# A change to a kernel

A Trainium2 kernel in raw Bass. Each change is traced through the code before it is run; then its result is given, and at the end why.

## The inputs

From the reference program:

~~~python
kernel_name = 'mk_gps_d1_gnn_r32_79edb9'
~~~

The reference program's inputs, by name, type and shape:

~~~text
x: float32 [3125, 256]
src: int32 [53125]
dst: int32 [53125]
L0_gnn_W: float32 [256, 256]
L0_gnn_b: float32 [256]
L0_gnn_gamma: float32 [256]
L0_gnn_beta: float32 [256]
L0_mix_w_qkv: float32 [256, 768]
L0_mix_b_qkv: float32 [768]
L0_mix_norm_g: float32 [256]
L0_mix_norm_b: float32 [256]
L0_mix_w_fc1: float32 [256, 768]
L0_mix_b_fc1: float32 [768]
L0_mix_w_fc2: float32 [768, 256]
L0_mix_b_fc2: float32 [256]
L0_ffn_Wr: float32 [256, 8]
L0_ffn_br: float32 [8]
L0_ffn_ln_g: float32 [8, 256]
L0_ffn_ln_b: float32 [8, 256]
L0_ffn_W1: float32 [8, 256, 1024]
L0_ffn_b1: float32 [8, 1024]
L0_ffn_W2: float32 [8, 1024, 256]
L0_ffn_b2: float32 [8, 256]
~~~

## The kernel

This version passes the check below. Parts that the changes do not touch are left out, as marked.

~~~python
from contextlib import ExitStack, contextmanager
import concourse.bass as bass
from concourse import mybir
F32 = mybir.dt.float32
BF16 = mybir.dt.bfloat16
F16 = mybir.dt.float16
I32 = mybir.dt.int32
U32 = mybir.dt.uint32
ALU = mybir.AluOpType
ACT = mybir.ActivationFunctionType
AX_X = mybir.AxisListType.X
RMAX = bass.bass_isa.ReduceOp.max
P = 128
EPS = 1e-5
CHUNK = 5
GT = 8
UP = 256.0
PARTS = ((0, 0), (0, 1), (1, 0))
SLOTS = 4
def held(eng, passed, sem, value):
    eng.wait_ge(sem, value)
    if not isinstance(value, int):
        eng.sem_inc(passed, 1)
class Chain:
    def __init__(self, eng, sem, passed):
        self.eng, self.sem, self.passed = eng, sem, passed
        self.base = 0
        self.n = 0
    def __call__(self, ins):
        ins.then_inc(self.sem, 1)
        self.n += 1
        held(self.eng, self.passed, self.sem, self.base + self.n)
    @contextmanager
    def loop(self, trips, per):
        start = self.n
        with self.eng.Fori(0, trips) as i:
            self.base, self.n = i * per + start, 0
            yield i
            assert self.n == per, (self.n, per)
        self.base, self.n = 0, start + trips * per
def gps_layer(nc, x, src, dst, gW, gb, ggamma, gbeta, wqkv, bqkv, ng, nb, wfc1, bfc1, wfc2, bfc2,
              Wr, br, lng, lnb, W1, b1, W2, b2, out):
    N, D = x.shape
    NE = src.shape[0]
    E, _, H = W1.shape
    HID = wfc1.shape[1]
    K = D // P
    KM = HID // P
    KH = H // P
    T = -(-N // P)
    LAST = N - (T - 1) * P
    NC = T // CHUNK
    G = -(-NE // (P * GT))
    EG = P * GT
    EL = NE - (G - 1) * EG
    EROW, EREM = EL // GT, EL % GT
    HI = 32
    PAD_DST = P * HI + P - 1
    TOPK = 2
    HD = 64
    SCALE = float(HD) ** -0.5
    W = TOPK * N // P + E
    WC = K * H + KH * D
    EARLY = 1
    assert T == NC * CHUNK and D == K * P and 2 * T + 2 == G and G % SLOTS == 0 and G // 2 == T + 1
    table = nc.dram_tensor("h_table", (T * P, D), F32).ap()
    slots = nc.dram_tensor("slot_rows", ((W + 1) * P, D), F32).ap()
    yrows = nc.dram_tensor("expert_rows", (W * P, D), F32).ap()
    with ExitStack() as ctx:
        ctx.enter_context(nc.allow_non_contiguous_dma("index lists of eight edges a partition"))
        def sb(name, shape, dt=F32):
            return ctx.enter_context(nc.sbuf_tensor(name, shape, dt))
        def sem(name):
            return ctx.enter_context(nc.semaphore(name))
        wall = sb("wall", [P, E * WC])
# ... lines 76 to 78 left out
        def room(cols):
            a = cursor[0]
            cursor[0] += cols
            assert cursor[0] <= E * WC
            return wall[:, a:a + cols]
        ring = room(SLOTS * GT * D).rearrange("p (s c) -> p s c", s=SLOTS * GT)
        hot = [room(GT // 2 * P).rearrange("p (j n) -> p j n", j=GT // 2) for _ in range(2)]
        hot_lo = [room(GT * P // 2).bitcast(BF16).rearrange("p (j n) -> p j n", j=GT) for _ in range(2)]
# ... lines 87 to 101 left out
        hn_s = room(D)
        hnT_f = room(D)
        hnT = [room(D // 2).bitcast(F16) for _ in range(2)]
        h1_f = room(HID)
        h1 = [room(HID // 2).bitcast(F16) for _ in range(2)]
        att = room(K * HD).rearrange("p (k n) -> p k n", k=K)
        atb = room(K * P).rearrange("p (k n) -> p k n", k=K)
        atT = room(K * P).rearrange("p (k n) -> p k n", k=K)
        dst_i = room(G * GT).bitcast(I32)
        tmp_i = room(G * GT).bitcast(I32)
        hi_f = room(G * GT)
        NV = 2 * K + KM + K + 2 * E * K + E * KH
        vrow = room(P)
        VNG, VNB, VF1, VBQ, VLG, VLB, VB1 = 0, K, 2 * K, 2 * K + KM, 3 * K + KM, 3 * K + KM + E * K, 3 * K + KM + 2 * E * K
        vcol = sb("vcol", [P, NV])
        bqkv_s = room(3 * D)
        bfc2_s = room(D)
# ... lines 119 to 121 left out
        ident = sb("ident", [P, P])
        iota_i = room(P).bitcast(I32)
        iotap_i = sb("iotap_i", [P, 1], I32)
        iota_f = sb("iota_f", [P, P])
        iota_b = sb("iota_b", [P, P], BF16)
        iotap = sb("iotap", [P, 1])
        before = sb("before", [P, P])
        ones = sb("ones", [P, P])
        zeros = room(512)
        gb_b = sb("gb_b", [P, D])
        gg_b = sb("gg_b", [P, D])
        gbe_b = sb("gbe_b", [P, D])
        wr_s = sb("wr_s", [P, K, E])
        br_s = sb("br_s", [1, E])
        src_i = room(G * GT).bitcast(I32)
        lo_f = room(G * GT).rearrange("p (g j) -> p g j", j=GT)
        lo_b = room(G * GT // 2).bitcast(BF16).rearrange("p (g j) -> p g j", j=GT)
        hi_b = room(G * GT // 2).bitcast(BF16).rearrange("p (g j) -> p g j", j=GT)
        dst_f = room(G * GT).rearrange("p (g j) -> p g j", j=GT)
        shifted = room(GT)
        idx_s = [sb(f"idx_s{k}", [P, GT], I32) for k in range(SLOTS)]
        gm = sb("gm", [P, 2, G])
        gall = sb("gall", [P, 2, G])
        blk_i = sb("blk_i", [P, G], I32)
        blk_f = sb("blk_f", [P, G])
        wide_f = sb("wide_f", [P, 1])
        wide_i = sb("wide_i", [P, 1], I32)
        mhi = sb("mhi", [P, G])
        mlo = sb("mlo", [P, G])
# ... lines 151 to 176 left out
        tl = sb("tl", [P, 4, E])
        tl_i = sb("tl_i", [P, E], I32)
        pos_i = sb("pos_i", [P, TOPK, T], I32)
        tile_f = sb("tile_f", [P, W + 1])
        tile_e = sb("tile_e", [P, W + 1], I32)
        acc_flat = acc[:, :, :].rearrange("p t d -> p (t d)")
        c2 = [0]
        def late(cols):
            a = c2[0]
            c2[0] += cols
            assert c2[0] <= (T + 1) * D
            return acc_flat[:, a:a + cols]
# ... lines 189 to 199 left out
        bank = [ctx.enter_context(nc.psum_tensor(f"bank{i}", [P, 512], F32)) for i in range(8)]
        w1e = wall[:, :].rearrange("p (e c) -> p e c", e=E)
        wpair = wall[:, :].bitcast(F16).rearrange("p (n h) -> p n h", h=2)
        NFC = (K * HID + KM * D) // 1024
        CC = 1024
        split_hi = [xre[:, 2 * b:2 * b + 2, :].rearrange("p u d -> p (u d)").bitcast(F16) for b in range(2)]
        passed = sem("passed")
# ... lines 207 to 215 left out
        late_in = sem("late_in")
# ... lines 217 to 242 left out
        sm_act = sem("attention_act")
        idx_ready = sem("idx_ready")
        gathered = [sem(f"gathered{k}") for k in range(SLOTS)]
        groups_ready = sem("groups_ready")
        hot_ready = sem("hot_ready")
        halves_summed = sem("halves_summed")
# ... lines 249 to 259 left out
        m1_added = sem("m1_added")
        hn_ready = sem("hn_ready")
        hnT_ps = sem("hnT_ps")
        hnT_ready = sem("hnT_ready")
        fc1_ps = sem("fc1_ps")
        fc1_act = sem("fc1_act")
        fc1_hi = sem("fc1_hi")
        fc1_lo = sem("fc1_lo")
        fc2_ps = sem("fc2_ps")
        mix_added = sem("mix_added")
        xre_in = sem("xre_in")
# ... lines 271 to 301 left out
        out_stored = sem("out_stored")
        NW = 5
        block = ctx.enter_context(nc.Block())
        @block.sync
        def _(sp):
            sp.wait_ge(cleared, 4)
            sp.dma_start(xn[:, 0:T - 1, :], x[0:(T - 1) * P, :].rearrange("(t p) d -> p t d", p=P)).then_inc(x_in, 16)
            sp.dma_start(xn[0:LAST, T - 1, :], x[(T - 1) * P:N, :]).then_inc(x_in, 16)
            for buf, vec in ((dst_i, dst), (src_i[:, :], src)):
                v = buf.rearrange("p (g j) -> p g j", j=GT)
                sp.dma_start(v[:, 0:G - 1, :], vec[0:(G - 1) * EG].rearrange("(g p j) -> p g j", p=P, j=GT)).then_inc(edges_in, 16)
                sp.dma_start(v[0:EROW, G - 1, :], vec[(G - 1) * EG:(G - 1) * EG + EROW * GT].rearrange("(p j) -> p j", j=GT)).then_inc(edges_in, 16)
                sp.dma_start(v[EROW:EROW + 1, G - 1, 0:EREM], vec[NE - EREM:NE].rearrange("(p j) -> p j", p=1)).then_inc(edges_in, 16)
            sp.dma_start(gW_s, gW.rearrange("(k p) n -> p k n", p=P)).then_inc(weights_in, 16)
            sp.dma_start(wqkv_s, wqkv.rearrange("(k p) n -> p k n", p=P)).then_inc(weights_in, 16)
            sp.dma_start(wfc1_s, wfc1.rearrange("(k p) n -> p k n", p=P)).then_inc(weights_in, 16)
            sp.dma_start(wfc2_s, wfc2.rearrange("(k p) n -> p k n", p=P)).then_inc(weights_in, 16)
            sp.dma_start(wr_s[:, :, :], Wr.rearrange("(k p) n -> p k n", p=P)).then_inc(weights_in, 16)
            def load_expert(e, done):
                sp.dma_start(w1e[:, e, 0:K * H].rearrange("p (k n) -> p k n", k=K),
                             W1[e].rearrange("(k p) n -> p k n", p=P)).then_inc(done, 16)
                sp.dma_start(w1e[:, e, K * H:WC].rearrange("p (k n) -> p k n", k=KH),
                             W2[e].rearrange("(k p) n -> p k n", p=P)).then_inc(done, 16)
            for e in range(EARLY):
                load_expert(e, early_in)
            sp.wait_ge(consts, 1)
            sp.dma_start(slots.rearrange("(w p) d -> p w d", p=P),
                         zeros[:, 0:D].unsqueeze(1).to_broadcast([P, W + 1, D])).then_inc(slots_zeroed, 16)
            for c in range(NC):
                sp.wait_ge(table_ready, c + 1)
                sp.dma_start(table[c * CHUNK * P:(c + 1) * CHUNK * P, :].rearrange("(t p) d -> p t d", p=P),
                             acc[:, c * CHUNK:(c + 1) * CHUNK, :]).then_inc(table_stored, 16)
            sp.wait_ge(aggregated, 1)
            sp.wait_ge(mix_added, T + 1)
            sp.wait_ge(slots_zeroed, 16)
            for e in range(EARLY, E):
                load_expert(e, late_in)
            for c in range(NC):
                if c:
                    sp.wait_ge(xre_used, c)
                a = c * CHUNK
                n = CHUNK if c < NC - 1 else CHUNK - 1
                sp.dma_start(xre[:, 0:n, :], x[a * P:(a + n) * P, :].rearrange("(t p) d -> p t d", p=P)).then_inc(xre_in, 16)
                if c == NC - 1:
                    sp.dma_start(xre[0:LAST, CHUNK - 1, :], x[(T - 1) * P:N, :]).then_inc(xre_in, 16)
            sp.wait_ge(rows_routed, 16 * TOPK * T)
            sp.sem_inc(xe_transposed, 1)
            with sp.Fori(0, W) as w:
                held(sp, passed, xe_transposed, w + 1)
                sp.dma_start(xe, slots[bass.ts(w, P), :]).then_inc(xe_in, 16)
                e = sp.value_load(tile_e[0:1, bass.ds(w, 1)], min_val=0, max_val=E - 1)
                held(sp, passed, y_ready, w + 1)
                sp.dma_start(b2t[:, w % 2, :], b2[e, :].partition_broadcast(P)).then_inc(bias_in, 16)
            sp.wait_ge(xe_transposed, W + 1)
            sp.dma_start(xe, slots[W * P:(W + 1) * P, :]).then_inc(xe_in, 16)
            for c in range(NC):
                a = c * CHUNK
                n = CHUNK if c < NC - 1 else CHUNK - 1
                sp.wait_ge(out_ready, c + 1)
                sp.dma_start(out[a * P:(a + n) * P, :].rearrange("(t p) d -> p t d", p=P), xn[:, a:a + n, :]).then_inc(out_stored, 16)
# ... lines 362 to 364 left out
        def _(pool):
            g = nc.gpsimd
            g.memset(xn[:, T - 1, :], 0.0).then_inc(cleared, 1)
            g.memset(dst_i[:, (G - 1) * GT:], PAD_DST).then_inc(cleared, 1)
            g.memset(src_i[:, (G - 1) * GT:], 0).then_inc(cleared, 1)
            g.memset(xre[:, CHUNK - 1, :], 0.0).then_inc(cleared, 1)
            g.iota(iota_i, pattern=[[1, P]], base=0, channel_multiplier=0).then_inc(iotas, 1)
            g.iota(iotap_i[:, :], pattern=[[0, 1]], base=0, channel_multiplier=1).then_inc(iotas, 1)
            g.memset(acc[:, T, :], 0.0).then_inc(cleared, 1)
            pool.wait_ge(extremes, 1)
            g.partition_all_reduce(gall[:, :, :].rearrange("p a g -> p (a g)"), gm[:, :, :].rearrange("p a g -> p (a g)"), P, RMAX).then_inc(extremes_all, 1)
            pool.sem_inc(halves_summed, 2 * SLOTS)
            pool.wait_ge(edges_in, 96)
            pool.wait_ge(table_stored, 16 * NC)
            with pool.Fori(0, G // SLOTS) as r:
                for k in range(SLOTS):
                    held(pool, passed, halves_summed, 2 * SLOTS * r + 2 * k + 2)
                    g.tensor_copy(idx_s[k][:, :], src_i[:, bass.ds((SLOTS * r + k) * GT, GT)]).then_inc(idx_ready, 1)
                    held(pool, passed, idx_ready, SLOTS * r + k + 1)
                    for j in range(GT):
                        g.indirect_dma_start(ring[:, k * GT + j, :], None, table,
                                             bass.IndirectOffsetOnAxis(ap=idx_s[k][:, j:j + 1].bitcast(U32), axis=0)).then_inc(gathered[k], 16)
                    if k >= 1:
                        pool.wait_ge(gathered[k - 1], (r + 1) * (16 * GT))
                        pool.sem_inc(groups_ready, 1)
                pool.wait_ge(gathered[SLOTS - 1], (r + 1) * (16 * GT))
                pool.sem_inc(groups_ready, 1)
            pool.wait_ge(windows_known, 1)
            wide = pool.value_load(wide_i[0:1, 0:1], min_val=0, max_val=1)
            with pool.If(wide):
                pool.wait_ge(groups_added, G + 1)
                g.dma_start(acc[:, 0:T, :], table.rearrange("(t p) d -> p t d", p=P)).then_inc(wide_reloaded, 16)
                pool.sem_inc(wide_summed, 1)
                with pool.Fori(0, G) as q:
                    held(pool, passed, wide_summed, q * T + 1)
                    g.tensor_copy(idx_s[0][:, :], src_i[:, bass.ds(q * GT, GT)]).then_inc(wide_idx, 1)
                    held(pool, passed, wide_idx, q + 1)
                    for j in range(GT):
                        g.indirect_dma_start(ring[:, j, :], None, table,
                                             bass.IndirectOffsetOnAxis(ap=idx_s[0][:, j:j + 1].bitcast(U32), axis=0)).then_inc(wide_gathered, 16)
            pool.wait_ge(pos_ready, 1)
            pool.wait_ge(slots_zeroed, 16)
            for t in range(T):
                n = P if t < T - 1 else LAST
                for j in range(TOPK):
                    g.indirect_dma_start(slots, bass.IndirectOffsetOnAxis(ap=pos_i[0:n, j, t:t + 1].bitcast(U32), axis=0),
                                         acc[0:n, t, :], None).then_inc(rows_routed, 16)
            with pool.Fori(0, W) as w:
                held(pool, passed, y_ready, w + (TOPK + 1))
                g.dma_start(yrows[bass.ts(w, P), :], ys).then_inc(y_stored, 16)
            pool.wait_ge(y_stored, 16 * W)
            for t in range(T):
                n = P if t < T - 1 else LAST
                for j, y in enumerate((y1, y2)):
                    g.indirect_dma_start(y[0:n, t, :], None, yrows,
                                         bass.IndirectOffsetOnAxis(ap=pos_i[0:n, j, t:t + 1].bitcast(U32), axis=0)).then_inc(picked[t // CHUNK], 16)
        @block.scalar
        def _(act):
            s = nc.scalar
            for r, n, vec in ((VNG, K, ng), (VNB, K, nb), (VF1, KM, bfc1), (VBQ, K, bqkv[0:D])):
                act.dma_start(vrow[r:r + n, :], vec.rearrange("(r p) -> r p", p=P)).then_inc(vrows_in, 16)
            for r, mat in ((VLG, lng), (VLB, lnb)):
# ... lines 427 to 430 left out
            act.dma_start(br_s[:, :], br.unsqueeze(0)).then_inc(rows_in, 16)
            for buf, vec in ((gb_b, gb), (gg_b, ggamma), (gbe_b, gbeta)):
                act.dma_start(buf[:, :], vec.partition_broadcast(P)).then_inc(bcast_in, 16)
            act.wait_ge(vcol_ps, 1)
            s.activation(vcol[:, :], bank[7][:, 0:NV], ACT.Copy).then_inc(vcol_ok, 1)
            act.wait_ge(wT_ps, 1)
            s.activation(gWT, bank[6][:, :].rearrange("p (k n) -> p k n", k=K), ACT.Copy).then_inc(wT_ok, 1)
            act.wait_ge(wT_ps, 2)
            s.activation(wqT, bank[7][:, :].rearrange("p (k n) -> p k n", k=K), ACT.Copy).then_inc(wT_ok, 1)
            for c in range(NC):
                act.wait_ge(var_ready, c + 1)
# ... lines 442 to 445 left out
            for c in range(NFC):
                a = slice(c * CC, (c + 1) * CC)
                if c:
                    act.wait_ge(fc_split, c)
                s.activation(wfc_hi[0], wfc[:, a], ACT.Copy, scale=UP).then_inc(fc_hi, 1)
                act.wait_ge(fc_lo, c + 1)
                s.activation(wfc_pair[:, a, 0], wfc_hi[0], ACT.Copy).then_inc(fc_split, 1)
            act.sem_inc(xs_used, 1)
            with act.Fori(0, T) as t:
                held(act, passed, xs_used, t + 1)
                s.activation(xs, xn[:, t, :], ACT.Copy).then_inc(xs_ready, 1)
                held(act, passed, xT_ps, t + 1)
                s.activation(xT_s, bank[2][:, 0:D].rearrange("p (k n) -> p k n", k=K), ACT.Copy).then_inc(xT_ready, 1)
                held(act, passed, h_ps, t + 1)
                s.activation(acc[:, t, :], bank[4][:, 0:D], ACT.Copy).then_inc(h_ready, 1)
            act.wait_ge(var_ready, NC + 1)
            s.activation(std[:, :], var[:, :], ACT.Sqrt).then_inc(std_ready, 1)
            act.wait_ge(sm_pe, 1)
            s.activation(srow[0:1, :], bank[6][0:1, 0:D], ACT.Copy).then_inc(sm_act, 1)
            act.wait_ge(sm_pe, 3)
            s.activation(xtv, bank[7][:, :].rearrange("p (k n) -> p k n", k=K), ACT.Copy).then_inc(sm_act, 1)
            act.wait_ge(sm_dve, 3)
            for k in range(K):
                s.activation(atb[:, k, 0:HD], att[:, k, :], ACT.Exp, bias=mneg[:, k:k + 1], accum_out=msum[:, k:k + 1]).then_inc(sm_act, 1)
            act.wait_ge(sm_pe, 5)
            s.activation(atT, bank[6][:, 0:K * P].rearrange("p (k n) -> p k n", k=K), ACT.Copy).then_inc(sm_act, 1)
            act.wait_ge(sm_pe, 6)
            s.activation(wqa, bank[7][:, :].rearrange("p (k n) -> p k n", k=K), ACT.Copy).then_inc(sm_act, 1)
            act.wait_ge(sm_pe, 7)
            s.activation(bqa[0:1, :], bank[6][0:1, 0:D], ACT.Copy).then_inc(sm_act, 1)
            act.wait_ge(xs_used, T + 1)
            with act.Fori(0, T) as t:
                s.activation(xs, xn[:, t, :], ACT.Copy).then_inc(xs_ready, 1)
                held(act, passed, xT_ps, t + (T + 1))
                s.activation(xT_s, bank[2][:, 0:D].rearrange("p (k n) -> p k n", k=K), ACT.Copy).then_inc(xT_ready, 1)
            act.wait_ge(var_ready, NC + 2)
            s.activation(std[:, :], var[:, :], ACT.Sqrt).then_inc(std_ready, 1)
            with act.Fori(0, T) as t:
                held(act, passed, fc1_ps, t + 1)
                held(act, passed, fc1_lo, t + 1)
                for m in range(KM):
                    ins = s.activation(h1_f[:, m * P:(m + 1) * P], bank[2 + m // 4][:, m % 4 * P:(m % 4 + 1) * P], ACT.Gelu,
                                       bias=vcol[:, VF1 + m:VF1 + m + 1], scale=1.0 / UP)
                ins.then_inc(fc1_act, 1)
                held(act, passed, fc1_act, t + 1)
                s.activation(h1[0], h1_f, ACT.Copy).then_inc(fc1_hi, 1)
            for c in range(NC):
                for b in range(3):
                    act.wait_ge(var_ready, NC + 3 + 3 * c + b)
                    s.activation(std[:, 0:CHUNK], var[:, 0:CHUNK], ACT.Sqrt).then_inc(std_ready, 1)
                for u in range(CHUNK):
                    t = c * CHUNK + u
                    act.wait_ge(x2T_ps, t + 1)
                    s.activation(x2T[:, :, :], bank[2][:, 0:D].rearrange("p (k n) -> p k n", k=K), ACT.Copy).then_inc(x2T_ready, 1)
                    act.wait_ge(lg_ps, t + 1)
                    s.activation(lg[:, t, :], bank[4][:, 0:E], ACT.Copy).then_inc(lg_ready, 1)
            act.wait_ge(rt_dve, 1)
            s.activation(pr[:, :, :], lg[:, :, :], ACT.Exp).then_inc(rt_act, 1)
            act.wait_ge(early_in, 32 * EARLY)
            act.wait_ge(late_in, 32 * (E - EARLY))
            act.sem_inc(split_low, 1)
            with act.Fori(0, E * WC // CC // 2) as i:
                for b in range(2):
                    c = 2 * i + b
                    s.activation(split_hi[b], wall[:, bass.ts(c, CC)], ACT.Copy, scale=UP).then_inc(split_cast, 1)
                for b in range(2):
                    c = 2 * i + b
                    held(act, passed, split_low, c + 2)
                    s.activation(wpair[:, bass.ts(c, CC), 0], split_hi[b], ACT.Copy).then_inc(weights_split, 1)
                held(act, passed, weights_split, 2 * i + 2)
            b1_cols = vcol[:, VB1:VB1 + E * KH].rearrange("p (e k) -> p e k", k=KH)
            act.wait_ge(rows_routed, 16 * TOPK * T)
            act.sem_inc(hidden_lo, 1)
            def activate(w):
                e = act.value_load(tile_e[0:1, bass.ds(w, 1)], min_val=0, max_val=E - 1)
                s.activation(bcol, b1_cols[:, e, :], ACT.Copy).then_inc(act_step, 1)
                held(act, passed, act_step, w + 1)
                held(act, passed, up_done, w + 1)
                held(act, passed, hidden_lo, w + 1)
                for m in range(KH):
                    ins = s.activation(h_f[:, m * P:(m + 1) * P], bank[m // 4][:, m % 4 * P:(m % 4 + 1) * P], ACT.Gelu,
                                       bias=bcol[:, m:m + 1], scale=1.0 / UP)
                ins.then_inc(activated, 1)
                held(act, passed, activated, w + 1)
            activate(0)
            s.activation(h_pair[0], h_f, ACT.Copy).then_inc(hidden_hi, 1)
            with act.Fori(0, W - 1) as i:
                activate(i + 1)
                held(act, passed, down_done, i + 1)
                s.activation(h_pair[0], h_f, ACT.Copy).then_inc(hidden_hi, 1)
        @block.tensor
        def _(pe):
            t_ = nc.tensor
            mm = t_.matmul
            def blocks(bk, n=K):
                return bank[bk][:, 0:n * P].rearrange("p (k n) -> p k n", k=n)
# ... lines 542 to 555 left out
            for b in range(2):
                mm(bank[b][:, :], zeros[:, 0:P], zeros[:, :], start=True, stop=False)
            pe.sem_inc(h_ready, 1)
            def histogram(b):
                for h in range(2):
                    held(pe, passed, onehot_made, 2 * b + h + 1)
                    for j in range(GT):
                        ins = mm(bank[1][:, HI:2 * HI], hot_lo[h][:, j, :], hot_hi[h][:, j, :], start=False, stop=False, skip_group_check=True)
                    ins.then_inc(onehot_used, 1)
            with pe.Fori(0, T) as t:
                held(pe, passed, xs_ready, t + 1)
                for k in range(K):
# ... lines 568 to 610 left out
            for k in range(K):
                for q in range(K):
                    ins = mm(bank[7][:, k * D + q * P:k * D + (q + 1) * P], wqT[:, q, k * P:(k + 1) * P], atT[:, q, :], start=True, stop=True)
            ins.then_inc(sm_pe, 1)
            for q in range(K):
                ins = mm(bank[6][0:1, q * P:(q + 1) * P], vcol[:, VBQ + q:VBQ + q + 1], atT[:, q, :], start=True, stop=True)
            ins.then_inc(sm_pe, 1)
            pe.wait_ge(sm_act, 7)
            def group(g):
                held(pe, passed, groups_ready, g + 1)
                held(pe, passed, groups_added, g + 1)
                half = GT // 2
                for h in range(2):
                    held(pe, passed, hot_ready, 2 * g + h + 1)
                    for j in range(half):
                        ins = mm(bank[0][:, 0:D], hot[h][:, j, :], ring[:, g % SLOTS * GT + (h * half + j), :],
                                 start=(h == 0 and j == 0), stop=(h == 1 and j == half - 1))
                    ins.then_inc(halves_summed, 1)
            pe.sem_inc(m1_added, 1)
            pe.sem_inc(mix_added, 1)
            with pe.Fori(0, T) as t:
                held(pe, passed, xs_ready, t + (T + 1))
                for k in range(K):
                    ins = t_.transpose(bank[2][:, k * P:(k + 1) * P], xs[:, k * P:(k + 1) * P], ident[:, :])
                ins.then_inc(xT_ps, 1)
                group(t)
                held(pe, passed, xT_ready, t + (T + 1))
                held(pe, passed, m1_added, t + 1)
                for k in range(K):
                    mm(bank[5][:, 0:D], xT_s[:, k, :], wqa[:, k, :], start=(k == 0), stop=False)
                mm(bank[5][:, 0:D], ones[0:1, :], bqa[0:1, :], start=False, stop=True).then_inc(m1_ps, 1)
            pe.wait_ge(fc_split, NFC)
            pe.wait_ge(fc_bias, 1)
            fc1_pair = wfc_pair[:, 0:K * HID, :].rearrange("p (k n) h -> p k n h", k=K)
            fc2_pair = wfc_pair[:, K * HID:, :].rearrange("p (k n) h -> p k n h", k=KM)
            def mixer_up(t):
                for k in range(K):
                    ins = t_.transpose(bank[4][:, k * P:(k + 1) * P], hn_s[:, k * P:(k + 1) * P], ident[:, :])
                ins.then_inc(hnT_ps, 1)
            def mixer_hidden(t):
                held(pe, passed, hnT_ready, t + 1)
                if not isinstance(t, int):
                    held(pe, passed, fc1_act, t)
                for m in range(KM):
                    n = 0
                    for k in range(K):
                        for wh, xh in PARTS:
                            n += 1
                            ins = mm(bank[2 + m // 4][:, m % 4 * P:(m % 4 + 1) * P], fc1_pair[:, k, m * P:(m + 1) * P, wh],
                                     hnT[xh][:, k * P:(k + 1) * P], start=(n == 1), stop=(n == K * len(PARTS)))
                ins.then_inc(fc1_ps, 1)
            def mixer_down(t):
                held(pe, passed, fc1_lo, t + 2)
                held(pe, passed, mix_added, t + 1)
                for m in range(KM):
                    for wh, xh in PARTS:
                        mm(bank[5][:, 0:D], h1[xh][:, m * P:(m + 1) * P], fc2_pair[:, m, :, wh], start=(m == 0 and wh == 0 and xh == 0), stop=False)
                mm(bank[5][:, 0:D], ones[0:1, :], bfc2_s[0:1, :], start=False, stop=True).then_inc(fc2_ps, 1)
            pe.wait_ge(hn_ready, 1)
            mixer_up(0)
            mixer_hidden(0)
            group(T)
            with pe.Fori(0, T - 1) as t:
                held(pe, passed, hn_ready, t + 2)
                mixer_up(t + 1)
                mixer_down(t)
                mixer_hidden(t + 1)
                group(t + (T + 1))
            mixer_down(T - 1)
            group(G - 2)
            group(G - 1)
            pe.wait_ge(windows_known, 1)
            wide = pe.value_load(wide_i[0:1, 0:1], min_val=0, max_val=1)
            with pe.If(wide):
                pe.sem_inc(wide_added, 1)
                with pe.Fori(0, G) as q:
                    held(pe, passed, wide_gathered, q * (16 * GT) + 16 * GT)
                    with pe.Fori(0, T) as b:
                        n = q * T + b
                        held(pe, passed, wide_hot, n + 1)
# ... lines 691 to 711 left out
            def transpose_rows(w):
                held(pe, passed, xe_in, 16 * w + 16)
                for k in range(K):
                    ins = t_.transpose(bank[6][:, k * P:(k + 1) * P], xe[:, k * P:(k + 1) * P], ident[:, :])
                ins.then_inc(xe_transposed, 1)
            pairs = wpair.rearrange("p (e n) h -> p e n h", e=E)
            def up(w):
                e = pe.value_load(tile_e[0:1, bass.ds(w, 1)], min_val=0, max_val=E - 1)
                held(pe, passed, xeT_ready, w + 1)
                if not isinstance(w, int):
                    held(pe, passed, activated, w)
                for m in range(KH):
# ... lines 724 to 731 left out
            def down(w):
                e = pe.value_load(tile_e[0:1, bass.ds(w, 1)], min_val=0, max_val=E - 1)
                held(pe, passed, hidden_lo, w + 2)
                held(pe, passed, y_ready, w + TOPK)
                n = 0
                for m in range(KH):
                    for wh, xh in PARTS:
                        n += 1
                        c = K * H + m * D
                        ins = mm(bank[7][:, 0:D], h_pair[xh][:, m * P:(m + 1) * P], pairs[:, e, c:c + D, wh],
                                 start=(n == 1), stop=(n == KH * len(PARTS)))
                ins.then_inc(down_done, 1)
# ... lines 744 to 746 left out
            transpose_rows(1)
            with pe.Fori(0, W - 1) as i:
                up(i + 1)
                transpose_rows(i + 2)
# ... lines 751 to 753 left out
        def _(dve):
# ... lines 755 to 765 left out
            def statistics(n, inv_n=1.0 / D):
                me, ve, mo, vo = (st[:, 0:n, q] for q in (1, 2, 4, 5))
                v.tensor_tensor(small[:, 0, 0:n], me, mo, ALU.add)
                v.tensor_tensor(small[:, 1, 0:n], me, mo, ALU.subtract)
                step(v.tensor_tensor(small[:, 2, 0:n], ve, vo, ALU.add))
                v.tensor_scalar(mean[:, 0:n], small[:, 0, 0:n], 0.5, None, ALU.mult)
                v.scalar_tensor_tensor(small[:, 3, 0:n], small[:, 1, 0:n], 0.25, small[:, 1, 0:n], ALU.mult, ALU.mult)
                step(v.tensor_scalar(small[:, 2, 0:n], small[:, 2, 0:n], inv_n, EPS, ALU.mult, ALU.add))
                v.tensor_tensor(var[:, 0:n], small[:, 2, 0:n], small[:, 3, 0:n], ALU.add).then_inc(var_ready, 1)
            def normalise(dest, source, n):
                for u in range(n):
                    ins = v.tensor_scalar(dest[:, u, :], source[:, u, :], mean[:, u:u + 1], rstd[:, u:u + 1],
                                          ALU.subtract, ALU.mult)
                return ins
# ... lines 780 to 816 left out
            for c in range(NFC):
                a = slice(c * CC, (c + 1) * CC)
                dve.wait_ge(fc_hi, c + 1)
                v.scalar_tensor_tensor(wfc_pair[:, a, 1], wfc[:, a], UP, wfc_hi[0], ALU.mult, ALU.subtract).then_inc(fc_lo, 1)
            dve.sem_inc(onehot_used, 2)
            step(v.tensor_scalar(blk_f[:, :], gm[:, 0, :], -1.0, None, ALU.mult))
            with dve.Fori(0, G // 2) as b:
                for h in range(2):
                    held(dve, passed, onehot_used, 2 * b + h + 1)
# ... lines 826 to 872 left out
            ins.then_inc(sm_dve, 1)
            def window_hot(g, h):
                held(dve, passed, halves_summed, 2 * SLOTS + 2 * g + h - 1)
                v.tensor_tensor(hot[h], lo_f[:, g, h * (GT // 2):(h + 1) * (GT // 2)].unsqueeze(2).to_broadcast([P, GT // 2, P]),
                                iota_f[:, :].unsqueeze(1).to_broadcast([P, GT // 2, P]), ALU.is_equal).then_inc(hot_ready, 1)
            def window_hots(g):
                for h in range(2):
                    window_hot(g, h)
            def add_window(g):
                held(dve, passed, halves_summed, 2 * SLOTS + 2 * g + 2)
                held(dve, passed, groups_added, g + 1)
                b = dve.value_load(blk_i[0:1, bass.ds(g, 1)], min_val=0, max_val=T - 1)
                v.scalar_tensor_tensor(acc[:, b, :], bank[0][:, 0:D], mhi[:, bass.ds(g, 1)], acc[:, b, :], ALU.mult, ALU.add)
                v.scalar_tensor_tensor(acc[:, b + 1, :], bank[0][:, 0:D], mlo[:, bass.ds(g, 1)], acc[:, b + 1, :],
                                       ALU.mult, ALU.add).then_inc(groups_added, 1)
            dve.sem_inc(groups_added, 1)
            dve.wait_ge(table_stored, 16 * NC)
            window_hots(0)
            with step.loop(T, 1) as t:
                held(dve, passed, m1_ps, t + 1)
                step(v.tensor_tensor(xn[:, t, :], bank[5][:, 0:D], xn[:, t, :], ALU.add))
                v.bn_stats(st[:, t, :], xn[:, t, :]).then_inc(m1_added, 1)
                window_hots(t + 1)
                add_window(t)
            dve.wait_ge(m1_added, T + 1)
            statistics(T)
            dve.wait_ge(std_ready, NC + 2)
            step(v.reciprocal(rstd[:, :], std[:, :]))
            def normal_tile(t):
                v.tensor_scalar(hn_s, xn[:, t, :], mean[:, bass.ds(t, 1)], rstd[:, bass.ds(t, 1)], ALU.subtract, ALU.mult).then_inc(hn_ready, 1)
            def split_tile(t, last=False):
                held(dve, passed, hnT_ps, t + 1)
                for dest in (hnT[0], hnT_f):
                    for k in range(K):
                        ins = v.tensor_scalar(dest[:, k * P:(k + 1) * P], bank[4][:, k * P:(k + 1) * P],
                                              vcol[:, VNG + k:VNG + k + 1], vcol[:, VNB + k:VNB + k + 1], ALU.mult, ALU.add)
                step(ins)
                v.tensor_tensor(hnT[1], hnT_f, hnT[0], ALU.subtract).then_inc(hnT_ready, 1)
            def low_hidden(t):
                held(dve, passed, fc1_hi, t + 1)
                v.tensor_tensor(h1[1], h1_f, h1[0], ALU.subtract).then_inc(fc1_lo, 1)
            def add_mixer(t):
                held(dve, passed, fc2_ps, t + 1)
                v.scalar_tensor_tensor(xn[:, t, :], bank[5][:, 0:D], 1.0 / UP, xn[:, t, :], ALU.mult, ALU.add).then_inc(mix_added, 1)
            dve.sem_inc(fc1_lo, 1)
            normal_tile(0)
            split_tile(0)
            normal_tile(1)
            window_hots(T + 1)
            low_hidden(0)
            add_window(T)
            with step.loop(T - 2, 1) as i:
                split_tile(i + 1)
                normal_tile(i + 2)
                add_mixer(i)
                window_hot(i + (T + 2), 0)
                low_hidden(i + 1)
                window_hot(i + (T + 2), 1)
                add_window(i + (T + 1))
            split_tile(T - 1)
            add_mixer(T - 2)
            window_hots(2 * T)
            low_hidden(T - 1)
            add_window(2 * T - 1)
            add_mixer(T - 1)
            window_hots(G - 1)
            add_window(G - 2)
            add_window(G - 1)
            dve.wait_ge(groups_added, G + 1)
            dve.wait_ge(windows_known, 1)
            wide = dve.value_load(wide_i[0:1, 0:1], min_val=0, max_val=1)
            with dve.If(wide):
                dve.wait_ge(wide_reloaded, 16)
                with dve.Fori(0, G) as q:
                    v.tensor_copy(shifted, dst_f[:, q, :]).then_inc(wide_shifted, 1)
                    with dve.Fori(0, T) as b:
                        n = q * T + b
                        held(dve, passed, wide_shifted, n + q + 1)
# ... lines 951 to 964 left out
            for c in range(NC):
                a = slice(c * CHUNK, (c + 1) * CHUNK)
                z, xc = acc[:, a, :], xn[:, a, :]
                def wide(row):
                    return row[:, :].unsqueeze(1).to_broadcast([P, CHUNK, D])
                step(v.tensor_tensor(z, z, dinv[:, a].unsqueeze(2).to_broadcast([P, CHUNK, D]), ALU.mult))
                step(v.tensor_tensor(z, z, wide(gb_b), ALU.add))
                def layer_norm(dest, source, k):
                    for u in range(CHUNK):
                        ins = v.bn_stats(st[:, u, :], source[:, u, :])
                    step(ins)
                    statistics(CHUNK)
                    dve.wait_ge(std_ready, k)
                    step(v.reciprocal(rstd[:, 0:CHUNK], std[:, 0:CHUNK]))
                    return normalise(dest, source, CHUNK)
                k += 1
                step(layer_norm(z, z, k))
                step(v.tensor_tensor(z, z, wide(gg_b), ALU.mult))
                step(v.tensor_tensor(z, z, wide(gbe_b), ALU.add))
                step(v.scalar_tensor_tensor(xc, z, 0.0, xc, ALU.max, ALU.add))
                dve.wait_ge(xre_in, 16 * (c + 1) if c < NC - 1 else 16 * (NC + 1))
                v.tensor_tensor(xc, xc, xre[:, :, :], ALU.add).then_inc(xre_used, 1)
                dve.wait_ge(xre_used, c + 1)
# ... lines 988 to 995 left out
            def per_tile(a):
                return a[:, :].unsqueeze(2).to_broadcast([P, T, E])
# ... lines 998 to 1004 left out
            def largest(mask, top):
                step(v.tensor_reduce(top[:, :], pr[:, :, :], AX_X, ALU.max))
                step(v.tensor_tensor(tmpr, pr[:, :, :], per_tile(top), ALU.is_lt))
                step(v.scalar_tensor_tensor(tmpr, tmpr, float(E), io8, ALU.mult, ALU.add))
                step(v.tensor_reduce(r2[:, :], tmpr, AX_X, ALU.min))
                step(v.tensor_tensor(mask[:, :, :], io8, per_tile(r2), ALU.is_equal))
# ... lines 1011 to 1044 left out
            dve.wait_ge(pos_ready, 1)
            with dve.Fori(0, E * WC // CC // 2) as i:
                for b in range(2):
                    c = 2 * i + b
                    held(dve, passed, split_cast, c + 1)
                    v.scalar_tensor_tensor(wpair[:, bass.ts(c, CC), 1], wall[:, bass.ts(c, CC)], UP, split_hi[b], ALU.mult, ALU.subtract).then_inc(split_low, 1)
            lg_cols = vcol[:, VLG:VLG + E * K].rearrange("p (e k) -> p e k", k=K)
            lb_cols = vcol[:, VLB:VLB + E * K].rearrange("p (e k) -> p e k", k=K)
            dve.wait_ge(rows_routed, 16 * TOPK * T)
            def expert_input(w):
                e = dve.value_load(tile_e[0:1, bass.ds(w, 1)], min_val=0, max_val=E - 1)
                v.tensor_copy(gcol[:, 0:K], lg_cols[:, e, :])
                step(v.tensor_copy(gcol[:, K:2 * K], lb_cols[:, e, :]))
                held(dve, passed, xe_transposed, w + 2)
                for dest in (xeT[0], xeT_f):
                    for q in range(K):
                        ins = v.tensor_scalar(dest[:, q * P:(q + 1) * P], bank[6][:, q * P:(q + 1) * P], gcol[:, q:q + 1],
                                              gcol[:, K + q:K + q + 1], ALU.mult, ALU.add)
                step(ins)
                v.tensor_tensor(xeT[1], xeT_f, xeT[0], ALU.subtract).then_inc(xeT_ready, 1)
            def low_part(w):
                held(dve, passed, hidden_hi, w + 1)
                v.tensor_tensor(h_pair[1], h_f, h_pair[0], ALU.subtract).then_inc(hidden_lo, 1)
            def finish_tile(w, first=False):
                held(dve, passed, down_done, w + 1)
                held(dve, passed, bias_in, 16 * w + 16)
                if not first:
                    held(dve, passed, y_stored, 16 * w)
                v.scalar_tensor_tensor(ys, bank[7][:, 0:D], 1.0 / UP, b2t[:, w % 2, :], ALU.mult, ALU.add).then_inc(y_ready, 1)
# ... lines 1074 to 1093 left out
INS = ['x', 'src', 'dst', 'L0_gnn_W', 'L0_gnn_b', 'L0_gnn_gamma', 'L0_gnn_beta', 'L0_mix_w_qkv', 'L0_mix_b_qkv',
       'L0_mix_norm_g', 'L0_mix_norm_b', 'L0_mix_w_fc1', 'L0_mix_b_fc1', 'L0_mix_w_fc2', 'L0_mix_b_fc2',
       'L0_ffn_Wr', 'L0_ffn_br', 'L0_ffn_ln_g', 'L0_ffn_ln_b', 'L0_ffn_W1', 'L0_ffn_b1', 'L0_ffn_W2', 'L0_ffn_b2']
def kernel(**inputs):
# ... lines 1098 to 1102 left out
    for name in INS:
        a = np.ascontiguousarray(inputs[name])
        arrays[f"in_{name}"] = a
        args.append(nc.dram_tensor(f"in_{name}", a.shape, mybir.dt.from_np(a.dtype), kind="ExternalInput").ap())
    args.append(nc.dram_tensor("out_x", inputs["x"].shape, F32, kind="ExternalOutput").ap())
# ... lines 1108 to 1111 left out
~~~

## The check

Each version is built for the chip and then run in the instruction-level simulator with its race detector on. The run must end, and the outputs must be finite and agree with the reference within bounds. A version can fail by a data race, a semaphore race, a deadlock, NaN or inf, wrong values, a read of memory that it has not written, or a refusal by the build. The simulator fills memory that was never written with NaN and refuses most reads of bytes that still belong to an earlier tile.

## Change 1, to the kernel above

~~~diff
--- before.py
+++ after.py
@@ -133,7 +133,7 @@
         gbe_b = sb("gbe_b", [P, D])
         wr_s = sb("wr_s", [P, K, E])
         br_s = sb("br_s", [1, E])
-        src_i = room(G * GT).bitcast(I32)
+        src_i = room((G + 1) * GT).bitcast(I32)
         lo_f = room(G * GT).rearrange("p (g j) -> p g j", j=GT)
         lo_b = room(G * GT // 2).bitcast(BF16).rearrange("p (g j) -> p g j", j=GT)
         hi_b = room(G * GT // 2).bitcast(BF16).rearrange("p (g j) -> p g j", j=GT)
@@ -308,7 +308,7 @@
             sp.dma_start(xn[:, 0:T - 1, :], x[0:(T - 1) * P, :].rearrange("(t p) d -> p t d", p=P)).then_inc(x_in, 16)
             sp.dma_start(xn[0:LAST, T - 1, :], x[(T - 1) * P:N, :]).then_inc(x_in, 16)
             for buf, vec in ((dst_i, dst), (src_i[:, :], src)):
-                v = buf.rearrange("p (g j) -> p g j", j=GT)
+                v = buf[:, 0:G * GT].rearrange("p (g j) -> p g j", j=GT)
                 sp.dma_start(v[:, 0:G - 1, :], vec[0:(G - 1) * EG].rearrange("(g p j) -> p g j", p=P, j=GT)).then_inc(edges_in, 16)
                 sp.dma_start(v[0:EROW, G - 1, :], vec[(G - 1) * EG:(G - 1) * EG + EROW * GT].rearrange("(p j) -> p j", j=GT)).then_inc(edges_in, 16)
                 sp.dma_start(v[EROW:EROW + 1, G - 1, 0:EREM], vec[NE - EREM:NE].rearrange("(p j) -> p j", p=1)).then_inc(edges_in, 16)
@@ -375,25 +375,27 @@
             g.partition_all_reduce(gall[:, :, :].rearrange("p a g -> p (a g)"), gm[:, :, :].rearrange("p a g -> p (a g)"), P, RMAX).then_inc(extremes_all, 1)
             pool.sem_inc(halves_summed, 2 * SLOTS)
             pool.wait_ge(edges_in, 96)
+            g.tensor_copy(idx_s[0][:, :], src_i[:, 0:GT]).then_inc(idx_ready, 1)
             pool.wait_ge(table_stored, 16 * NC)
             with pool.Fori(0, G // SLOTS) as r:
                 for k in range(SLOTS):
                     held(pool, passed, halves_summed, 2 * SLOTS * r + 2 * k + 2)
-                    g.tensor_copy(idx_s[k][:, :], src_i[:, bass.ds((SLOTS * r + k) * GT, GT)]).then_inc(idx_ready, 1)
                     held(pool, passed, idx_ready, SLOTS * r + k + 1)
                     for j in range(GT):
                         g.indirect_dma_start(ring[:, k * GT + j, :], None, table,
                                              bass.IndirectOffsetOnAxis(ap=idx_s[k][:, j:j + 1].bitcast(U32), axis=0)).then_inc(gathered[k], 16)
-                    if k >= 1:
-                        pool.wait_ge(gathered[k - 1], (r + 1) * (16 * GT))
-                        pool.sem_inc(groups_ready, 1)
-                pool.wait_ge(gathered[SLOTS - 1], (r + 1) * (16 * GT))
-                pool.sem_inc(groups_ready, 1)
+                        if j == 0:
+                            held(pool, passed, gathered[k - 1], (r if k == 0 else r + 1) * (16 * GT))
+                            pool.sem_inc(groups_ready, 1)
+                            g.tensor_copy(idx_s[(k + 1) % SLOTS][:, :], src_i[:, bass.ds((SLOTS * r + k + 1) * GT, GT)]).then_inc(idx_ready, 1)
+            pool.wait_ge(gathered[SLOTS - 1], G // SLOTS * (16 * GT))
+            pool.sem_inc(groups_ready, 1)
             pool.wait_ge(windows_known, 1)
             wide = pool.value_load(wide_i[0:1, 0:1], min_val=0, max_val=1)
             with pool.If(wide):
                 pool.wait_ge(groups_added, G + 1)
                 g.dma_start(acc[:, 0:T, :], table.rearrange("(t p) d -> p t d", p=P)).then_inc(wide_reloaded, 16)
+                pool.wait_ge(idx_ready, G + 1)
                 pool.sem_inc(wide_summed, 1)
                 with pool.Fori(0, G) as q:
                     held(pool, passed, wide_summed, q * T + 1)
@@ -480,7 +482,7 @@
                 s.activation(xT_s, bank[2][:, 0:D].rearrange("p (k n) -> p k n", k=K), ACT.Copy).then_inc(xT_ready, 1)
             act.wait_ge(var_ready, NC + 2)
             s.activation(std[:, :], var[:, :], ACT.Sqrt).then_inc(std_ready, 1)
-            with act.Fori(0, T) as t:
+            def mixer_activate(t):
                 held(act, passed, fc1_ps, t + 1)
                 held(act, passed, fc1_lo, t + 1)
                 for m in range(KM):
@@ -488,6 +490,11 @@
                                        bias=vcol[:, VF1 + m:VF1 + m + 1], scale=1.0 / UP)
                 ins.then_inc(fc1_act, 1)
                 held(act, passed, fc1_act, t + 1)
+            mixer_activate(0)
+            s.activation(h1[0], h1_f, ACT.Copy).then_inc(fc1_hi, 1)
+            with act.Fori(0, T - 1) as i:
+                mixer_activate(i + 1)
+                held(act, passed, fc2_ps, i + 1)
                 s.activation(h1[0], h1_f, ACT.Copy).then_inc(fc1_hi, 1)
             for c in range(NC):
                 for b in range(3):
@@ -617,7 +624,7 @@
             ins.then_inc(sm_pe, 1)
             pe.wait_ge(sm_act, 7)
             def group(g):
-                held(pe, passed, groups_ready, g + 1)
+                held(pe, passed, groups_ready, g + 2)
                 held(pe, passed, groups_added, g + 1)
                 half = GT // 2
                 for h in range(2):
@@ -644,12 +651,13 @@
             fc1_pair = wfc_pair[:, 0:K * HID, :].rearrange("p (k n) h -> p k n h", k=K)
             fc2_pair = wfc_pair[:, K * HID:, :].rearrange("p (k n) h -> p k n h", k=KM)
             def mixer_up(t):
+                held(pe, passed, hn_ready, t + 1)
                 for k in range(K):
                     ins = t_.transpose(bank[4][:, k * P:(k + 1) * P], hn_s[:, k * P:(k + 1) * P], ident[:, :])
                 ins.then_inc(hnT_ps, 1)
             def mixer_hidden(t):
                 held(pe, passed, hnT_ready, t + 1)
-                if not isinstance(t, int):
+                if not isinstance(t, int) or t > 0:
                     held(pe, passed, fc1_act, t)
                 for m in range(KM):
                     n = 0
@@ -666,16 +674,18 @@
                     for wh, xh in PARTS:
                         mm(bank[5][:, 0:D], h1[xh][:, m * P:(m + 1) * P], fc2_pair[:, m, :, wh], start=(m == 0 and wh == 0 and xh == 0), stop=False)
                 mm(bank[5][:, 0:D], ones[0:1, :], bfc2_s[0:1, :], start=False, stop=True).then_inc(fc2_ps, 1)
-            pe.wait_ge(hn_ready, 1)
             mixer_up(0)
             mixer_hidden(0)
+            mixer_up(1)
             group(T)
-            with pe.Fori(0, T - 1) as t:
-                held(pe, passed, hn_ready, t + 2)
-                mixer_up(t + 1)
+            with pe.Fori(0, T - 2) as t:
+                mixer_hidden(t + 1)
+                mixer_up(t + 2)
                 mixer_down(t)
-                mixer_hidden(t + 1)
                 group(t + (T + 1))
+            mixer_hidden(T - 1)
+            mixer_down(T - 2)
+            group(G - 3)
             mixer_down(T - 1)
             group(G - 2)
             group(G - 1)
@@ -889,11 +899,11 @@
             dve.wait_ge(table_stored, 16 * NC)
             window_hots(0)
             with step.loop(T, 1) as t:
+                add_window(t)
+                window_hots(t + 1)
                 held(dve, passed, m1_ps, t + 1)
                 step(v.tensor_tensor(xn[:, t, :], bank[5][:, 0:D], xn[:, t, :], ALU.add))
                 v.bn_stats(st[:, t, :], xn[:, t, :]).then_inc(m1_added, 1)
-                window_hots(t + 1)
-                add_window(t)
             dve.wait_ge(m1_added, T + 1)
             statistics(T)
             dve.wait_ge(std_ready, NC + 2)
@@ -902,11 +912,11 @@
                 v.tensor_scalar(hn_s, xn[:, t, :], mean[:, bass.ds(t, 1)], rstd[:, bass.ds(t, 1)], ALU.subtract, ALU.mult).then_inc(hn_ready, 1)
             def split_tile(t, last=False):
                 held(dve, passed, hnT_ps, t + 1)
-                for dest in (hnT[0], hnT_f):
-                    for k in range(K):
-                        ins = v.tensor_scalar(dest[:, k * P:(k + 1) * P], bank[4][:, k * P:(k + 1) * P],
-                                              vcol[:, VNG + k:VNG + k + 1], vcol[:, VNB + k:VNB + k + 1], ALU.mult, ALU.add)
+                for k in range(K):
+                    ins = v.tensor_scalar(hnT_f[:, k * P:(k + 1) * P], bank[4][:, k * P:(k + 1) * P],
+                                          vcol[:, VNG + k:VNG + k + 1], vcol[:, VNB + k:VNB + k + 1], ALU.mult, ALU.add)
                 step(ins)
+                step(v.tensor_copy(hnT[0], hnT_f))
                 v.tensor_tensor(hnT[1], hnT_f, hnT[0], ALU.subtract).then_inc(hnT_ready, 1)
             def low_hidden(t):
                 held(dve, passed, fc1_hi, t + 1)
@@ -918,22 +928,27 @@
             normal_tile(0)
             split_tile(0)
             normal_tile(1)
-            window_hots(T + 1)
+            split_tile(1)
+            normal_tile(2)
             low_hidden(0)
-            add_window(T)
-            with step.loop(T - 2, 1) as i:
-                split_tile(i + 1)
-                normal_tile(i + 2)
+            with step.loop(T - 3, 2) as i:
+                add_window(i + T)
+                window_hots(i + (T + 1))
+                split_tile(i + 2)
+                normal_tile(i + 3)
                 add_mixer(i)
-                window_hot(i + (T + 2), 0)
                 low_hidden(i + 1)
-                window_hot(i + (T + 2), 1)
-                add_window(i + (T + 1))
+            add_window(2 * T - 3)
+            window_hots(2 * T - 2)
             split_tile(T - 1)
+            add_mixer(T - 3)
+            low_hidden(T - 2)
+            add_window(2 * T - 2)
+            window_hots(2 * T - 1)
             add_mixer(T - 2)
-            window_hots(2 * T)
             low_hidden(T - 1)
             add_window(2 * T - 1)
+            window_hots(2 * T)
             add_mixer(T - 1)
             window_hots(G - 1)
             add_window(G - 2)
~~~

### Trace

1. Hunks, in order.
- a. `src_i` grows from `G * GT` to `(G + 1) * GT` int32 columns of `wall`; later `room` buffers shift by GT = 8 columns.
- b. SP: index DMAs use `buf[:, 0:G * GT]`.
- c. Pool: first `idx_s[0]` copy hoisted; the copy of group n+1 into `idx_s[(k + 1) % SLOTS]` and the `gathered[k - 1]` wait move behind the first gather of group n; `groups_ready` gets one more increment; a final `gathered[3]` wait; `idx_ready >= G + 1` in the wide branch.
- d. ACT: `mixer_activate`, first trip peeled, `fc2_ps` wait before the `h1[0]` copy.
- e. PE: `group` waits `groups_ready >= g + 2`.
- f. PE: `hn_ready` wait inside `mixer_up`; `fc1_act` wait for int t > 0.
- g. PE: mixer order becomes hidden(t+1), up(t+2), down(t), group; banks 2/3, 4, 5, 0.
- h. DVE first loop: `add_window(t)`, `window_hots(t + 1)` before the `m1_ps` wait.
- i. DVE `split_tile`: `hnT[0]` by `tensor_copy` from `hnT_f`, two steps.
- j. DVE mixer schedule reordered, `step.loop(T - 3, 2)`.

2. `src_i` tail. The last copy (r = G/4 − 1, k = 3) reads columns G·8 to G·8+8. `g.memset(src_i[:, (G - 1) * GT:], 0)` is open-ended and now covers them. Its order before the DMAs is `sp.wait_ge(cleared, 4)`, and the copy follows `edges_in >= 96`. Written before read. Growth is 32 bytes; the space total cannot be formed.

3. Pool counts. With n = 4r + k, `idx_ready` is 1 from the prologue and n+2 after group n's copy; group n waits for n+1, met by the copy in group n−1. `groups_ready`: at r=0, k=0 the wait is `gathered[-1] >= 0`, count 1. At group n the increment makes n+1 and means group n−1 landed. So group g is signalled by g+2; group G−1 by the final increment, G+1. This matches hunk e. `gathered[k-1]` values: r=1, k=0 waits `gathered[3] >= 128`; r=1, k=2 waits `gathered[1] >= 256`. Both are full counts of 8 × 16.

4. Can `idx_s[(k+1)%4]` be overwritten under a gather? It was last read by group n−3's gathers, whose `gathered` wait passed during group n−2, followed by `sem_inc(passed, 1)`. Closed. The last copy into `idx_s[0]` is ordered before the wide branch by `pool.wait_ge(idx_ready, G + 1)`.

5. Dependency: group g's signal needs the wait of group g+1, `halves_summed >= 2(g+1)+2`. With the seed of 8 this needs group g−3 summed, which PE has done before `group(g)`. No cycle.

6. The r=0, k=0 value is the expression `r * 128` evaluating to 0 on a semaphore not yet incremented; it passes at once. How the race check treats a runtime wait of 0 is not printed, and the Trainium skill does not say. `mixer_down(T - 2)` and similar int waits skip `passed`, as `held` is written.

7. First DVE loop. `add_window(t)` waits `halves_summed >= 8 + 2t + 2`, PE's `group(t)`, which needs `hot_ready >= 2t+2` from `window_hots(t)` of the previous trip and `groups_added >= t+1` from `add_window(t−1)`. PE's m1 matmul follows `group(t)` and waits `m1_added >= t+1` from trip t−1. All met in order; `per` stays 1.

8. Window calls in the mixer phase. Hots up to T come from `window_hots(0)` and the first loop. The loop, i = 0..T−4, makes hots T+1..2T−3 and adds T..2T−4. The tail makes hots 2T−2, 2T−1, 2T, G−1 = 2T+1 and adds 2T−3, 2T−2, 2T−1, G−2, G−1. Each appears once, in order. PE groups: T, T+1..2T−2, G−3 = 2T−1, 2T, 2T+1. Complete. `step.loop(T - 3, 2)` holds one `split_tile`, two steps; the count agrees.

9. Deadlock run. PE: up0, hid0, up1, group(T), hid1, up2, down0, group(T+1). DVE: normal0, split0, normal1, split1, normal2, low0, add(T), hots(T+1), split2, normal3, add_mixer0, low1. down0 needs `fc1_lo >= 2` (low0), reached before any wait on down0. split2 needs up2, which needs normal2 and hid1 (`fc1_act >= 1`). ACT activate(1) needs hid1 and low0, then `fc2_ps >= 1` (down0). low1 needs that copy. group(T+1) needs hots(T+1) and add(T). The tail: add(2T−2) after down(T−3); down(T−2) needs low(T−2) and `mix_added >= T−1` (add_mixer(T−3)); group(2T−1) needs hots(2T−1); down(T−1) needs low(T−1). No cycle.

10. `h1[0]`, `h1[1]`, `h1_f`. The ACT copy for t+1 waits `fc2_ps >= t+1`, so down(t) has read `h1[0]`. low(t+1) waits `fc1_hi >= t+2`, after that copy, so `h1[1]` is safe. `h1_f` is rewritten after `fc1_lo >= t+2`, that is low(t). Banks 2/3: hid(t+1) waits `fc1_act >= t+1`. These close.

11. `hn_s` and bank 4. normal(t+1) follows split(t), which waited `hnT_ps >= t+1`, so up(t) has read `hn_s`. up(t+2) overwrites bank 4 after hid(t+1) waited `hnT_ready >= t+2`, split(t+1) done; up1 follows hid0 likewise. Ordered.

12. `hnT[0]`, `hnT[1]`: one pair only. Readers are the matmuls of `mixer_hidden(t)`; the writer is `split_tile(t+1)`, whose only cross-engine wait is `hnT_ps >= t+2`, incremented by the last transpose of up(t+1). PE issues hid(t) before up(t+1): hid0, up1; hid1, up2; hid(T−2), up(T−1). The Trainium skill, page "TensorE: Matmul & The Clock Gate", states that matmuls start and end in program order and that a transpose is a matmul, so the increment implies hid(t) finished reading. Before the change the order was the same kind (hid(t), group, up(t+1)); the line that closes it is `held(dve, passed, hnT_ps, t + 1)`.

13. `split_tile` neighbours. `step(ins)` orders `hnT_f` before the copy, the second step orders `hnT[0]` before the subtract. The next split's `hnT_f` writes follow the earlier subtract's read; split(t+1) waits on up(t+1), which follows hid(t), which waited `hnT_ready >= t+1`. Closed. fp32 to fp16 copy in SBUF is legal and gives the same rounding.

14. `window_hots(2 * T)` then `window_hots(G - 1)`: h=0 of G−1 waits `8 + 2(G−1) − 1`, the first half of group 2T, which PE runs after down(T−1) and after add(2T−1). add_mixer(T−1) precedes it. Met. Bank 5: down(t) waits `mix_added >= t+1`; down0's overwrite after the last m1 read is ordered through `m1_added >= T+1`, normal0 and `hn_ready`.

15. Partly left out: the definition of `step` and the buffers of lines 76–101; no printed line conflicts with the 8-column shift.

16. Weighing. Counts on `idx_ready`, `groups_ready`, `gathered` and the Chain agree, no cycle was found, and every reordered buffer has a closing wait. The riskiest new access is `split_tile(t+1)` writing `hnT` directly behind hid(t), closed by `held(dve, passed, hnT_ps, t + 1)`; next is the hoisted copy into `idx_s`, closed by the `gathered[k - 1]` wait. A residual risk lies in semaphore-race handling of `groups_ready` and the zero wait. The forecast is a pass.

Verdict before the run: it passes the check (chance of passing: 70 in 100).

### Result

The version failed with a data race.

~~~text
RaceCondition: Single-core race (core 0)
WRITE(wall) without proper synchronization with prior op READ(wall) which is Pool instruction #476, but this WRITE is only synchronized with Pool instructions through #467. The current op is SDMA packets on HWDGE queue of SP (qSPDynamicHW) engines 0,1,2,3,4,5,6,7,8,9,10,11,12,13,14,15 (#33 on engine 0).
Prior Instruction I-347 :  PL TensorCopy out=[dt.int32@idx_s0_set:[[8, 128], [1, 8]]] in=[dt.int32@wall_set:R[Pool_tmp_354][[32768, 128], [1, 8]]]  update:S[idx_ready]++1
Current Instruction I-95 :  SP DMACopy out=[dt.float32@wall_set+28672:[[32768, 128], [1024, 2], [1, 1024]]] in=[dt.float32@in_L0_ffn_W1_set+1835008:[[1024, 128], [131072, 2], [1, 1024]]] queue=qSPDynamicHW mode=Copy oob_is_err=True cce_op=AluOpType.bypass single_packet=False ant_dge_precooked=True  update:S[late_in]+=16
~~~

## Trying a fix

The pending WRITE is SP's I-95, a late `W1` load into `wall`. The prior READ is I-347, Pool #476, the look-ahead `tensor_copy` from `src_i`; SP is ordered only after Pool #467. Between two copies stand eight gathers, so #467 fits the copy for group G-1 and #476 the extra one at r = G/4 - 1, k = 3, which raises `idx_ready` to G+1. Inside the loop the highest wait is for G; G+1 is awaited only under `pool.If(wide)`. The final `groups_ready` increment follows the gathers' completion, but they use `idx_s[3]`, not this copy. Moving the copy one group ahead set this off. A repair must complete that copy before releasing group G-1. Waiting before the final increment covers both branches and carries the order through PE and DVE, likely to `aggregated`, which SP awaits.

~~~diff
--- before.py
+++ after.py
@@ -390,4 +390,5 @@
                             g.tensor_copy(idx_s[(k + 1) % SLOTS][:, :], src_i[:, bass.ds((SLOTS * r + k + 1) * GT, GT)]).then_inc(idx_ready, 1)
             pool.wait_ge(gathered[SLOTS - 1], G // SLOTS * (16 * GT))
+            pool.wait_ge(idx_ready, G + 1)
             pool.sem_inc(groups_ready, 1)
             pool.wait_ge(windows_known, 1)
~~~

The prologue gives one `idx_ready` increment and the loop gives G, so G+1 is reached by Pool's own increments. PE's `group(G - 1)` waits for `groups_ready >= G + 1`, now raised only after the last `src_i` read has completed, and the late loads likely follow that group through `aggregated`. No space or other count changes, and the wait in the wide branch becomes redundant. The remaining risk is a second race hidden by this one, in left-out lines or the reordered mixer. Chance of passing: 87 in 100.

The patched version passed the check.

The run confirms that awaiting the last copy clears the reported race; the patched version was not run on a chip. The patch cures the fault, keeps every part of the change and, of the `groups_ready` increments, delays only the last. "A repair must complete that copy before releasing group G-1" is too strong: a wait on SP directly before the late loads would also do. "the last `src_i` read" holds only outside the wide branch, which reads `src_i` again. That the order reaches SP through `aggregated` rests on a left-out line.

## Why change 1 failed

The message gives the rule: a write must be ordered after an earlier read of the same bytes. In the passing kernel every copy outside the wide branch was followed by a wait on `idx_ready` before its gathers, so the later signals carried its completion along.

The final `pool.sem_inc(groups_ready, 1)` alone does not: the Trainium skill, page "PSUM — Partial Sum Buffer", states that a sequencer instruction waits for earlier ones to be dispatched, not completed. By the code the extra copy's values are dead, since the wide branch rewrites `idx_s[0]` before any gather reads it (chip not run).

The trace in hindsight. Step 2 checked the extra read only against its writer ("Written before read") and never asked who writes those bytes next. Step 4 closed the copy on its destination, by a wait that stands inside `pool.If(wide)` and says nothing of the source when that branch is not taken. No step visited SP's late loads.

The printed code pointed to it: `room` returns `wall[:, a:a + cols]`, `w1e` views all of `wall`, and the late `load_expert` calls have as their last waits `aggregated` (whose increment is left out), `mix_added` and `slots_zeroed`. Step 3's own counts give the gap: the last group waits for G, the last copy makes G + 1.

Step 16's "every reordered buffer has a closing wait" does not hold for `src_i`, whose copy was hoisted. The zero wait that step 6 worried about stands unchanged in the patched version, which passed in the simulator.

To carry over. When a prefetch is hoisted one trip ahead, its last copy may have no consumer: check that on every branch its completion is ordered before anything overwrites its source, including through an alias of the same allocation.
